# A change to a kernel

A Trainium2 kernel in Tile for eight cores. Each change is traced through the code before it is run; then its result is given, and at the end why.

## The inputs

From the reference program:

~~~python
kernel_name = 'mk_conv_seq_d2_conv_nchw256_6929dd'
~~~

The reference program's inputs, by name, type and shape, before any split over the cores:

~~~text
x: bfloat16 [4, 256, 64, 64]
L0_conv_Wq: bfloat16 [64, 256]
L0_conv_bq: bfloat16 [64]
L0_conv_Wk: bfloat16 [64, 256]
L0_conv_bk: bfloat16 [64]
L0_conv_Wv: bfloat16 [64, 256]
L0_conv_bv: bfloat16 [64]
L0_conv_Wo: bfloat16 [256, 64]
L0_conv_bo: bfloat16 [256]
L0_conv_gamma: bfloat16 [1]
L1_conv_Wq: bfloat16 [32, 256]
L1_conv_bq: bfloat16 [32]
L1_conv_Wk: bfloat16 [32, 256]
L1_conv_bk: bfloat16 [32]
L1_conv_Wv: bfloat16 [256, 256]
L1_conv_bv: bfloat16 [256]
L1_conv_gamma: bfloat16 [1]
~~~

## The kernel

This version passes the check below.

~~~python
import concourse.bass as bass
import concourse.tile as tile
from concourse import mybir
from concourse.libnrt import PhysicalAddress, get_dma_mask_from_physical, logical_to_physical_core_id
_DT = mybir.dt
_AF = mybir.ActivationFunctionType
_ALU = mybir.AluOpType
_AX = mybir.AxisListType
_GROUPS = [9, 9, 6, 5, 3]
_SLOW = 3
_CH = [4, 4, 5, 2, 1]
_NCH = len(_CH)
def input_shard_spec():
    return {"x": (("core_a", "core_b"), None, None, None)}
def _phys(arm, rank):
    base = arm.logical - arm.logical % 8
    return logical_to_physical_core_id(base + rank, arm.node_id_4, trn_type="TRN2")
def _mask(arm, rank):
    return get_dma_mask_from_physical(arm.pa.phys, _phys(arm, rank))
def kernel(tc, ins, outs):
    nc = tc.nc
    bf, f16, f32 = _DT.bfloat16, _DT.float16, _DT.float32
    POOL, SP = mybir.EngineType.Pool, mybir.EngineType.SP
    g = lambda n: ins[n]
    out = outs[0].rearrange("b (t p) h w -> b p t (h w)", p=128)
    PE, ACT, DVE = mybir.EngineType.PE, mybir.EngineType.Activation, mybir.EngineType.DVE
    RO = bass.bass_isa.ReduceOp
    with (
        tc.sbuf_pool(name="const", bufs=1) as cp,
        tc.sbuf_pool(name="ework", bufs=28) as ep,
        tc.sbuf_pool(name="small", bufs=4) as sp,
        tc.sbuf_pool(name="vw", bufs=2) as vp,
        tc.tile_pool(name="dram", bufs=1, space=bass.MemoryType.DRAM) as dp,
    ):
        X = cp.tile([128, 2, 4096], bf, name="X")
        ST = cp.tile([128, 2], f32, name="ST")
        SR = cp.tile([128, 2], f32, name="SR")
        XT = [cp.tile([128, 512], f16, name=f"XT{i}") for i in range(2)]
        RX = [cp.tile([128, 512], f16, name=f"RX{i}") for i in range(2)]
        ORX = [cp.tile([128, 7, 2, 128 * n], bf, name=f"ORX{i}") for i, n in enumerate(_CH)]
        OUT = [cp.tile([128, 2, 128 * n], bf, name=f"OUT{i}") for i, n in enumerate(_CH)]
        NR = cp.tile([128, 64], f32, name="NR")
        SS = cp.tile([128, 64], f32, name="SS")
        Wt = cp.tile([128, 64], f32, name="Wt")
        ACC = cp.tile([128, 1024], f32, name="ACC")
        QV = cp.tile([128, 8192], f16, name="QV", tag="QV")
        Q0 = QV[:, 0:4096]
        V0 = QV[:, 4096:8192].bitcast(f32).rearrange("p (t c) -> p t c", c=64)
        K0 = cp.tile([128, 2, 512], f16, name="K0")
        WqT = cp.tile([128, 2, 128], bf, name="WqT")
        WkT = cp.tile([128, 2, 64], bf, name="WkT")
        WvT = cp.tile([128, 2, 64], bf, name="WvT")
        WvT1 = cp.tile([128, 2, 256], bf, name="WvT1")
        Wq1T = cp.tile([128, 2, 128], bf, name="Wq1T")
        Wk1T = cp.tile([128, 2, 64], bf, name="Wk1T")
        WoT = cp.tile([128, 256], f16, name="WoT")
        GH = cp.tile([128, 448], f16, name="GH")
        GL = cp.tile([128, 192], f16, name="GL")
        GF = cp.tile([64, 192], f32, name="GF")
        B1 = cp.tile([128, 4], f32, name="B1")
        Q1 = cp.tile([128, 2048], f16, name="Q1")
        K1 = cp.tile([128, 2048], f16, name="K1")
        V1 = cp.tile([128, 32, 258], bf, name="V1")
        with (
            tc.collective(
                replica_groups=[list(range(8))],
                shared_outs=[SR[:], RX[0][:], RX[1][:], *[o[:] for o in ORX]], sems=3 + _NCH,
            ) as cc,
            tc.psum_pool(name="psum", bufs=1, reuse_waits="tile") as pp,
            tc.manual_schedule(engines={PE, ACT, DVE, SP}),
        ):
            def ps(dtype=f32, n=1024):
                return pp.tile([128, n], dtype, name="ps", tag="ps", bufs=3)
            def acc_tile(i):
                return pp.tile([128, 512], f32, name=f"acc{i}", tag=f"acc{i}", bufs=1)
            h = nc.sync.partition_id() % 2
            xv = g("x")[0].rearrange("(t p) h w -> p t (h w)", p=128)
            W = cp.tile([128, 256], bf, name="Wqk")
            SA = cp.tile([128, 1], bf, name="SA")
            col = lambda n: g(n)[:].rearrange("(p o) -> p o", o=1)
            nc.scalar.dma_start(out=W[0:64, :], in_=g("L0_conv_Wq")[:, :])
            nc.scalar.dma_start(out=W[64:128, :], in_=g("L0_conv_Wk")[:, :])
            nc.scalar.dma_start(out=SA[64:128, :], in_=col("L0_conv_bk"))
            nc.scalar.dma_start(out=SA[0:64, :], in_=col("L0_conv_bq"))
            warm = sp.tile([128, 1], f32, name="warm")
            nc.vector.memset(warm[:], 0.0)
            nc.scalar.activation(warm[:], warm[:], _AF.Exp)
            for half in range(2):
                off = h * 2048 if half == 0 else (1 - h) * 2048
                for c in range(2):
                    for ct in range(2):
                        nc.sync.dma_start(
                            out=X[:, ct, half * 2048 + c * 1024 : half * 2048 + (c + 1) * 1024],
                            in_=xv[:, ct, bass.ds(off + c * 1024, 1024)],
                        )
            Wv = cp.tile([64, 256], bf, name="Wv")
            nc.sync.dma_start(out=Wv[:], in_=g("L0_conv_Wv")[:, :])
            SB = cp.tile([128, 8], bf, name="SB")
            SF0 = cp.tile([128, 2], f32, name="SF0")
            SF = cp.tile([128, 8], f32, name="SF")
            ident = cp.tile([128, 128], bf, name="ident")
            nc.gpsimd.memset(ident[:], 0.0)
            nc.gpsimd.affine_select(
                out=ident[:], in_=ident[:], compare_op=_ALU.not_equal, fill=1.0, base=0,
                pattern=[[-1, 128]], channel_multiplier=1,
            )
            BV = cp.tile([128, 64], bf, name="BV")
            nc.gpsimd.dma_start(out=BV[:], in_=g("L0_conv_bv")[:].partition_broadcast(128))
            nc.vector.memset(SB[:], 0.0)
            for r in (0, 64):
                nc.vector.memset(SB[r + 32 : r + 34, 1:2], 1.0)
                nc.vector.memset(SB[r + 32 : r + 33, 1:2], 256.0)
                nc.gpsimd.dma_start(out=SB[r : r + 32, 0:1], in_=col("L1_conv_bq"))
                nc.gpsimd.dma_start(out=SB[r : r + 32, 1:2], in_=col("L1_conv_bk"))
            nc.gpsimd.dma_start(out=SB[:, 2:4], in_=g("L0_conv_bo")[:].rearrange("(t p) -> p t", p=128))
            nc.gpsimd.dma_start(out=SB[:, 4:6], in_=g("L1_conv_bv")[:].rearrange("(t p) -> p t", p=128))
            nc.gpsimd.dma_start(out=SB[:, 6:7], in_=g("L0_conv_gamma")[:].partition_broadcast(128))
            nc.gpsimd.dma_start(out=SB[:, 7:8], in_=g("L1_conv_gamma")[:].partition_broadcast(128))
            Wo = cp.tile([128, 2, 64], bf, name="Wo")
            nc.sync.dma_start(out=Wo[:], in_=g("L0_conv_Wo")[:, :].rearrange("(t p) c -> p t c", p=128))
            W1 = cp.tile([64, 256], bf, name="W1")
            nc.sync.dma_start(out=W1[0:32, :], in_=g("L1_conv_Wq")[:, :])
            nc.sync.dma_start(out=W1[32:64, :], in_=g("L1_conv_Wk")[:, :])
            Wv1 = cp.tile([128, 2, 256], bf, name="Wv1")
            nc.sync.dma_start(out=Wv1[:], in_=g("L1_conv_Wv")[:, :].rearrange("(t p) c -> p t c", p=128))
            g0, g1 = SF[:, 6:7], SF[:, 7:8]
            for ct in range(2):
                p = ps(bf, 256)
                nc.tensor.transpose(p[:, 0:128], W[:, ct * 128 : (ct + 1) * 128], ident[:])
                nc.vector.tensor_copy(WkT[:, ct, :], p[:, 64:128])
                nc.scalar.copy(WqT[:, ct, 0:64], p[:, 0:64])
                nc.scalar.copy(WqT[:, ct, 64:128], p[:, 0:64])
            turn = [0]
            def scratch(dtype=f32):
                turn[0] ^= 1
                s = acc_tile(turn[0])[:]
                return s if dtype == f32 else s.bitcast(dtype)
            def kproj(ch):
                p = scratch()
                for ct in range(2):
                    for s in range(2):
                        nc.tensor.matmul(
                            p[64 * s : 64 * s + 64, :], WkT[:, ct, :],
                            X[:, ct, ch * 1024 + s * 512 : ch * 1024 + s * 512 + 512],
                            start=ct == 0, stop=ct == 1,
                        )
                if ch == 0:
                    b = ps(n=2)
                    for o in range(2):
                        for r in (0, 64):
                            nc.tensor.matmul(b[r : r + 64, o : o + 1], ident[:, 64 * o : 64 * o + 64], SA[:], start=True, stop=True)
                yield
                if ch == 0:
                    nc.vector.tensor_copy(SF0[:], b[:])
                    nc.vector.tensor_scalar(K0[:, ch, :], p, SF0[:, 1:2], None, op0=_ALU.add)
                else:
                    nc.scalar.activation(K0[:, ch, :], p, _AF.Identity, bias=SF0[:, 1:2])
            def qproj(c):
                p = scratch()
                for ct in range(2):
                    nc.tensor.matmul(p, WqT[:, ct, :], X[:, ct, c * 512 : (c + 1) * 512], start=ct == 0, stop=ct == 1)
                yield
                for a, b in ((0, 128), (128, 512)) if c == 0 else ((0, 512),):
                    nc.scalar.activation(Q0[:, c * 512 + a : c * 512 + b], p[:, a:b], _AF.Identity, bias=SF0[:, 0:1])
            def wvt():
                p = scratch(bf)
                for ct in range(2):
                    nc.tensor.transpose(p[:, ct * 64 : ct * 64 + 64], Wv[:, ct * 128 : (ct + 1) * 128], ident[0:64, 0:64])
                yield
                nc.scalar.copy(WvT[:].rearrange("p a b -> p (a b)"), p[:, 0:128])
            def vproj(t0):
                p = scratch()
                for k in range(8):
                    for ct in range(2):
                        nc.tensor.matmul(
                            p[:, k * 64 : k * 64 + 64], X[:, ct, (t0 + k) * 128 : (t0 + k + 1) * 128], WvT[:, ct, :],
                            start=ct == 0, stop=ct == 1,
                        )
                yield
                nc.vector.tensor_tensor(
                    V0[:, t0 : t0 + 8, :], p.rearrange("p (k c) -> p k c", k=8),
                    BV[:].unsqueeze(1).to_broadcast([128, 8, 64]), op=_ALU.add,
                )
            def prep0():
                nc.vector.memset(Wq1T[:], 0.0)
                nc.vector.memset(Wk1T[:], 0.0)
                nc.vector.memset(V1[:, :, 256:257], 1.0)
                nc.vector.tensor_copy(SF[:], SB[:])
            def prep_a(ct):
                p = scratch(bf)
                nc.tensor.transpose(p[:, 0:64], W1[:, ct * 128 : (ct + 1) * 128], ident[0:64, 0:64])
                for et in range(2):
                    nc.tensor.transpose(p[:, 128 + et * 128 : 256 + et * 128], Wv1[:, et, ct * 128 : (ct + 1) * 128], ident[:])
                nc.tensor.transpose(p[0:64, 512:640], Wo[:, ct, :], ident[:])
                yield
                for r in (0, 64):
                    nc.scalar.copy(Wq1T[:, ct, r : r + 32], p[:, 0:32])
                nc.scalar.copy(Wk1T[:, ct, 0:32], p[:, 32:64])
                nc.scalar.copy(WvT1[:, ct, :], p[:, 128:384])
                nc.scalar.activation(WoT[0:64, ct * 128 : (ct + 1) * 128], p[0:64, 512:640], _AF.Identity, scale=g0[0:64])
                if ct == 1:
                    nc.sync.dma_start(out=WoT[64:128, :], in_=WoT[0:64, :])
            def prep_b():
                p = scratch()
                for ct in range(2):
                    nc.tensor.matmul(p[0:64, 0:128], Wo[:, ct, :], Wq1T[:, ct, :], start=ct == 0, stop=ct == 1)
                for ct in range(2):
                    nc.tensor.matmul(p[0:64, 128:192], Wo[:, ct, :], Wk1T[:, ct, :], start=ct == 0, stop=ct == 1)
                for ct in range(2):
                    nc.tensor.matmul(p[0:64, 192:448], Wo[:, ct, :], WvT1[:, ct, :], start=ct == 0, stop=ct == 1)
                yield
                nc.scalar.activation(GF[:], p[0:64, 0:192], _AF.Identity, scale=g0[0:64])
                nc.scalar.activation(GH[0:64, :], p[0:64, 0:448], _AF.Identity, scale=g0[0:64])
                nc.sync.dma_start(out=GH[64:128, :], in_=GH[0:64, :])
            def prep_c():
                p = scratch()
                for ct in range(2):
                    nc.tensor.matmul(p[:, 0:1], Wq1T[:, ct, :], SB[:, 2 + ct : 3 + ct], start=ct == 0, stop=ct == 1)
                for r in range(2):
                    for ct in range(2):
                        nc.tensor.matmul(p[64 * r : 64 * r + 64, 1:2], Wk1T[:, ct, :], SB[:, 2 + ct : 3 + ct], start=ct == 0, stop=ct == 1)
                for et in range(2):
                    for ct in range(2):
                        nc.tensor.matmul(p[:, 2 + et : 3 + et], WvT1[:, ct, et * 128 : et * 128 + 128], SB[:, 2 + ct : 3 + ct], start=ct == 0, stop=ct == 1)
                yield
                nc.vector.tensor_tensor(GL[0:64, :], GF[:], GH[0:64, 0:192], op=_ALU.subtract)
                nc.sync.dma_start(out=GL[64:128, :], in_=GL[0:64, :])
                nc.vector.scalar_tensor_tensor(B1[:, 0:2], p[:, 0:2], g0, SF[:, 0:2], op0=_ALU.mult, op1=_ALU.add)
                nc.vector.scalar_tensor_tensor(B1[:, 2:4], p[:, 2:4], g0, SF[:, 4:6], op0=_ALU.mult, op1=_ALU.add)
                nc.vector.tensor_scalar(B1[:, 2:4], B1[:, 2:4], g1, None, op0=_ALU.mult)
                nc.vector.scalar_tensor_tensor(B1[:, 2:4], SF[:, 2:4], g0, B1[:, 2:4], op0=_ALU.mult, op1=_ALU.add)
            est = {}
            eps = {}
            def energy0(c):
                t, ch = c // 2, c % 2
                p = eps[c] = ps()
                for s in range(2):
                    nc.tensor.matmul(
                        p[:, s * 512 : (s + 1) * 512], Q0[64 * s : 64 * s + 64, t * 128 : (t + 1) * 128],
                        K0[64 * s : 64 * s + 64, ch, :], start=True, stop=True,
                    )
            def softmax0(c):
                e = est[c] = ep.tile([128, 1024], f16, name="E", tag="E")
                p = eps.pop(c)
                nc.vector.tensor_reduce(NR[:, c : c + 1], p[:], op=_ALU.max, axis=_AX.X, negate=True)
                nc.scalar.activation(e[:], p[:], _AF.Exp, bias=NR[:, c : c + 1], accum_out=SS[:, c : c + 1])
            state = {}
            class Group:
                def __init__(self, t0, t1, first):
                    self.t0, self.t1, self.first = t0, t1, first
                    self.nb, self.sl = t1 - t0, slice(2 * t0, 2 * t1)
                    self.acc = None
                    self.slow = False
                def s0(self):
                    gm = sp.tile([128, 1], f32, name="gm")
                    nc.vector.tensor_reduce(gm[:], NR[:, self.sl], op=_ALU.min, axis=_AX.X, negate=not self.slow)
                    if not self.first:
                        if self.slow:
                            nc.vector.tensor_tensor(gm[:], gm[:], state["nm"][:], op=_ALU.min)
                        else:
                            nc.vector.scalar_tensor_tensor(
                                gm[:], state["nm"][:], -1.0, gm[:], op0=_ALU.mult, op1=_ALU.max
                            )
                    if self.slow:
                        d = dp.tile([128], f32, name=f"gmd{self.t0}")
                        self.gb = sp.tile([128, 128], f32, name="gb")
                        nc.sync.dma_start(out=d[:].rearrange("(p o) -> p o", o=1), in_=gm[:])
                        nc.sync.dma_start(out=self.gb[:], in_=d[:].partition_broadcast(128))
                    else:
                        self.mr = sp.tile([128, 1], f32, name="mr")
                        nc.gpsimd.partition_all_reduce(self.mr[:], gm[:], 128, RO.max)
                def s1(self):
                    self.nm = sp.tile([128, 1], f32, name="nm")
                    if self.slow:
                        nc.vector.tensor_reduce(self.nm[:], self.gb[:], op=_ALU.min, axis=_AX.X)
                    else:
                        nc.vector.tensor_scalar(self.nm[:], self.mr[:], -1.0, None, op0=_ALU.mult)
                    sl = slice(0, 64) if self.t1 == 32 else self.sl
                    nc.scalar.activation(Wt[:, sl], NR[:, sl], _AF.Exp, bias=self.nm[:], scale=-1.0)
                    self.vw = vp.tile([128, 9, 2, 64], f16, name="vw")
                    if not self.first:
                        self.al = sp.tile([128, 1], f32, name="al")
                        nc.scalar.activation(self.al[:], state["nm"][:], _AF.Exp, bias=self.nm[:], scale=-1.0)
                    state["nm"] = self.nm
                def s2(self, a, b):
                    n = b - a
                    (nc.gpsimd if self.slow else nc.vector).tensor_tensor(
                        self.vw[:, a:b, :, :],
                        V0[:, self.t0 + a : self.t0 + b, :].unsqueeze(2).to_broadcast([128, n, 2, 64]),
                        Wt[:, 2 * (self.t0 + a) : 2 * (self.t0 + b)].rearrange("p (t c) -> p t c", c=2)
                        .unsqueeze(3).to_broadcast([128, n, 2, 64]),
                        op=_ALU.mult,
                    )
                def av(self, j):
                    if j == 0:
                        self.acc = [acc_tile(0), acc_tile(1)]
                    e, ch = est.pop(2 * self.t0 + j), j % 2
                    for s in range(2):
                        nc.tensor.matmul(
                            self.acc[ch][64 * s : 64 * s + 64, :], self.vw[:, j // 2, ch, :],
                            e[:, s * 512 : (s + 1) * 512], start=j < 2, stop=j >= 2 * self.nb - 2,
                        )
                def s4(self, chs=(0, 1)):
                    for ch in chs:
                        a = ACC[:, ch * 512 : (ch + 1) * 512]
                        if self.first:
                            nc.scalar.copy(a, self.acc[ch][:])
                        else:
                            nc.vector.scalar_tensor_tensor(a, a, self.al[:], self.acc[ch][:], op0=_ALU.mult, op1=_ALU.add)
            todo = {}
            def at(c, f, *a):
                todo.setdefault(c, []).append((f, a))
            def start(f, *a):
                r = f(*a)
                if r is not None:
                    next(r)
                    flying.append([r, 2 if f is vproj else 1])
            def finish():
                for e in list(flying):
                    e[1] -= 1
                    if e[1] == 0:
                        flying.remove(e)
                        for _ in e[0]:
                            pass
            flying = []
            extra = [
                (qproj, 1), (wvt,), (prep0,), (vproj, 0), None, (qproj, 2), (prep_a, 0), (prep_a, 1), (vproj, 8), None,
                (qproj, 3), (prep_b,), (vproj, 16), None, (prep_c,), (qproj, 4), (vproj, 24), None, (qproj, 5),
                (qproj, 6), (qproj, 7),
            ]
            for i, e in enumerate(extra):
                if e:
                    at(i + 1, start, *e)
            start(kproj, 0)
            start(qproj, 0)
            finish()
            start(kproj, 1)
            energy0(0)
            finish()
            energy0(1)
            groups = []
            t0 = 0
            for n in _GROUPS:
                groups.append(Group(t0, t0 + n, t0 == 0))
                t0 += n
            ready = {}
            for G in groups[:_SLOW]:
                G.slow = True
                cl = 2 * G.t1 - 1
                at(cl, G.s0)
                at(cl + 5, G.s1)
                m = (G.nb + 1) // 2
                at(cl + 6, G.s2, 0, m)
                at(cl + 6, G.s2, m, G.nb)
                ready[cl + 8] = G
            for G in groups[_SLOW:-1]:
                cl = 2 * G.t1 - 1
                at(cl, G.s0)
                at(cl + 1, G.s1)
                m = (G.nb + 1) // 2
                d = 2 if cl > 45 else 3
                at(cl + d, G.s2, 0, m)
                at(cl + d + 1, G.s2, m, G.nb)
                ready[cl + d + 1] = G
            avq, done = [], []
            def avs(n):
                for _ in range(n):
                    if not avq or done:
                        return
                    G, j = avq.pop(0)
                    G.av(j)
                    if j == 2 * G.nb - 1:
                        done.append(G)
            for c in range(64):
                if 0 < c < 62:
                    energy0(c + 2)
                softmax0(c)
                finish()
                if c == 0:
                    energy0(2)
                if done:
                    done.pop().s4()
                avs(2 if c % 2 or c >= 44 else 1)
                for f, a in todo.pop(c, []):
                    f(*a)
                if c in ready:
                    G = ready.pop(c)
                    avq += [(G, j) for j in range(2 * G.nb)]
            L = groups[-1]
            L.s0()
            for c in sorted(todo):
                for f, a in todo[c]:
                    f(*a)
            for c in sorted(ready):
                G = ready[c]
                avq += [(G, j) for j in range(2 * G.nb)]
            avs(8)
            G = done.pop()
            assert not avq
            def kx(cs):
                p = ps()
                for i, c in enumerate(cs):
                    for ct in range(2):
                        for hf in range(2):
                            jc = hf * 4 + c
                            nc.tensor.matmul(
                                p[64 * hf : 64 * hf + 64, i * 512 : (i + 1) * 512], Wk1T[:, ct, :],
                                X[:, ct, jc * 512 : (jc + 1) * 512], start=ct == 0, stop=False,
                            )
                return p
            def qx(cs):
                p = ps()
                for i, c in enumerate(cs):
                    for ct in range(2):
                        nc.tensor.matmul(
                            p[:, i * 512 : (i + 1) * 512], Wq1T[:, ct, :], X[:, ct, c * 512 : (c + 1) * 512],
                            start=ct == 0, stop=False,
                        )
                return p
            def att(jc):
                s = jc % 2
                return (XT if jc < 4 else RX)[jc % 4 // 2][64 * s : 64 * s + 64, :], slice(64 * s, 64 * s + 64)
            def ka(p, cs, hf):
                for w, last in ((GH, False), (GL, True)):
                    for i, c in enumerate(cs):
                        a, r = att(hf * 4 + c)
                        nc.tensor.matmul(
                            p[64 * hf : 64 * hf + 64, i * 512 : (i + 1) * 512], w[r, 128:192], a, start=False, stop=last
                        )
            def qa(p, cs):
                for w, last in ((GH, False), (GL, True)):
                    for i, c in enumerate(cs):
                        a, r = att(c)
                        nc.tensor.matmul(p[:, i * 512 : (i + 1) * 512], w[r, 0:128], a, start=False, stop=last)
            def qevac(p, cs):
                nc.scalar.activation(Q1[:, cs[0] * 512 : (cs[-1] + 1) * 512], p[:], _AF.Identity, bias=B1[:, 0:1])
            HELD = (0, 1)
            def vx(jc):
                p = ps()
                for k in range(4):
                    j = jc * 4 + k
                    for ct in range(2):
                        nc.tensor.matmul(
                            p[:, k * 256 : (k + 1) * 256], X[:, ct, j * 128 : (j + 1) * 128], WvT1[:, ct, :],
                            start=k % 2 == 0 and ct == 0, stop=k % 2 == 1 and ct == 1,
                        )
                return p
            vps = [vx(jc) for jc in HELD]
            L.s1()
            for jc, p in zip(HELD, vps):
                nc.scalar.activation(
                    V1[:, jc * 4 : jc * 4 + 4, 0:256].bitcast(f16), p[:].rearrange("p (k c) -> p k c", k=4),
                    _AF.Identity, scale=g1,
                )
            wa = sp.tile([128, 64], f32, name="wa")
            gs = sp.tile([128, 1], f32, name="gs")
            nc.vector.tensor_tensor(wa[:], Wt[:], SS[:], op=_ALU.mult)
            nc.vector.tensor_reduce(gs[:], wa[:], op=_ALU.add, axis=_AX.X)
            nc.gpsimd.partition_all_reduce(ST[:, 1:2], gs[:], 128, RO.add)
            nc.vector.tensor_copy(ST[:, 0:1], L.nm[:])
            L.s2(0, L.nb)
            G.s4()
            for j in range(2 * L.nb):
                L.av(j)
            kp01 = kx((0, 1))
            qp01 = qx((0, 1))
            kp23 = kx((2, 3))
            nmask = {}
            def swap(dst, src, sem):
                for arm in tc.SwitchCoreId([POOL]):
                    rank = arm.logical % 8
                    pa = PhysicalAddress.from_phys(_phys(arm, rank ^ 1), node_id=arm.node_id_4)
                    m = _mask(arm, rank ^ 1)
                    nmask[sem] = bin(m).count("1")
                    cc.remote_dma(
                        dst, src, remote_sem=cc.sems[sem], pid=pa.pnc, routing_id=pa.rid, dma_engine_mask=m
                    )
            def swapped(dst, sem):
                cc.wait_inc(cc.sems[sem], nmask[sem], acquire=[dst])
            swap(SR[:], ST[:], 0)
            swapped(SR[:], 0)
            fo = sp.tile([128, 8], f32, name="fo")
            nc.vector.tensor_tensor(fo[:, 0:1], ST[:, 0:1], SR[:, 0:1], op=_ALU.min)
            nc.scalar.activation(fo[:, 1:2], ST[:, 0:1], _AF.Exp, bias=fo[:, 0:1], scale=-1.0)
            nc.scalar.activation(fo[:, 2:3], SR[:, 0:1], _AF.Exp, bias=fo[:, 0:1], scale=-1.0)
            nc.vector.tensor_tensor(fo[:, 3:4], fo[:, 1:2], ST[:, 1:2], op=_ALU.mult)
            nc.vector.scalar_tensor_tensor(fo[:, 4:5], SR[:, 1:2], fo[:, 2:3], fo[:, 3:4], op0=_ALU.mult, op1=_ALU.add)
            nc.vector.reciprocal(fo[:, 5:6], fo[:, 4:5])
            nc.vector.tensor_tensor(fo[:, 6:7], fo[:, 5:6], fo[:, 1:2], op=_ALU.mult)
            nc.vector.tensor_tensor(fo[:, 7:8], fo[:, 6:7], L.al[:], op=_ALU.mult)
            nc.scalar.activation(ACC[:, 512:1024], ACC[:, 512:1024], _AF.Identity, scale=fo[:, 7:8])
            nc.vector.tensor_scalar(ACC[:, 0:512], ACC[:, 0:512], fo[:, 7:8], None, op0=_ALU.mult)
            for i in range(2):
                nc.vector.scalar_tensor_tensor(
                    XT[i][:], L.acc[i][:], fo[:, 6:7], ACC[:, i * 512 : (i + 1) * 512], op0=_ALU.mult, op1=_ALU.add
                )
                swap(RX[i][:], XT[i][:], 1 + i)
            swapped(RX[0][:], 1)
            swapped(RX[1][:], 2)
            def send(c):
                for arm in tc.SwitchCoreId([POOL]):
                    rank = arm.logical % 8
                    if rank:
                        pa = PhysicalAddress.from_phys(_phys(arm, 0), node_id=arm.node_id_4)
                        cc.remote_dma(
                            ORX[c][:, rank - 1, :, :], OUT[c][:], remote_sem=cc.sems[3 + c],
                            pid=pa.pnc, routing_id=pa.rid, dma_engine_mask=_mask(arm, 0),
                        )
            def write(c):
                i0 = 128 * sum(_CH[:c])
                n = 128 * _CH[c]
                for arm in tc.SwitchCoreId([POOL, SP]):
                    rank = arm.logical % 8
                    if rank == 0:
                        for r in range(8):
                            if r == 1:
                                k = sum(
                                    bin(get_dma_mask_from_physical(_phys(arm, q), arm.pa.phys)).count("1")
                                    for q in range(1, 8)
                                )
                                cc.wait_inc(cc.sems[3 + c], k, acquire=[ORX[c][:]])
                            src = OUT[c][:] if r == 0 else ORX[c][:, r - 1, :, :]
                            lo = (r % 2) * 2048 + i0
                            nc.sync.dma_start(out=out[r // 2][:, :, lo : lo + n], in_=src)
            RES = cp.tile([128, 2, 2048], f32, name="RES", tag="QV")
            def res1(c, ct):
                a, r = att(c)
                p = ps(n=512)[:]
                nc.tensor.matmul(p, WoT[r, ct * 128 : (ct + 1) * 128], a, start=True, stop=True)
                sl = slice(c * 512, (c + 1) * 512)
                nc.vector.scalar_tensor_tensor(RES[:, ct, sl], p, B1[:, 2 + ct : 3 + ct], X[:, ct, sl], op0=_ALU.add, op1=_ALU.add)
            def vpair(jc, parts=(0, 1)):
                halves = []
                for i in parts:
                    if i == 0:
                        banks = [acc_tile(n)[:] for n in range(2)]
                    else:
                        p = ps()
                        banks = [p[:, 0:512], p[:, 512:1024]]
                    halves.append((jc + i, banks, [banks[k // 2][:, k % 2 * 256 : k % 2 * 256 + 256] for k in range(4)]))
                for c, _, o in halves:
                    if c in HELD:
                        continue
                    for k in range(4):
                        j = c * 4 + k
                        for ct in range(2):
                            nc.tensor.matmul(
                                o[k], X[:, ct, j * 128 : (j + 1) * 128], WvT1[:, ct, :],
                                start=k % 2 == 0 and ct == 0, stop=False,
                            )
                for k in range(4):
                    for c, _, o in halves:
                        a, r = att(c)
                        nc.tensor.matmul(
                            o[k], a[:, k * 128 : (k + 1) * 128], GH[r, 192:448],
                            start=c in HELD and k % 2 == 0, stop=k % 2 == 1,
                        )
                for c, banks, _ in halves:
                    for i, bank in enumerate(banks):
                        v = V1[:, c * 4 + 2 * i : c * 4 + 2 * i + 2, 0:256]
                        src = bank.rearrange("p (k c) -> p k c", k=2)
                        if c in HELD:
                            nc.vector.scalar_tensor_tensor(v, src, g1, v.bitcast(f16), op0=_ALU.mult, op1=_ALU.add)
                        else:
                            nc.scalar.activation(v, src, _AF.Identity, scale=g1)
            mxt = {}
            def rmax(u):
                ib, k = u // 4, u % 4
                if k == 0:
                    mxt[ib] = sp.tile([128, 4], f32, name="mx")
                p = ps()
                for hf in range(2):
                    r = slice(64 * hf, 64 * hf + 64)
                    nc.tensor.matmul(
                        p[:, hf * 512 : (hf + 1) * 512], Q1[r, ib * 128 : (ib + 1) * 128],
                        K1[r, k * 512 : (k + 1) * 512], start=True, stop=True,
                    )
                nc.vector.tensor_reduce(mxt[ib][:, k : k + 1], p[:], op=_ALU.max, axis=_AX.X)
                if k == 3:
                    nm = sp.tile([128, 1], f32, name="nm1")
                    hl = sp.tile([128, 2], f16, name="hl")
                    nc.vector.tensor_reduce(nm[:], mxt[ib][:], op=_ALU.max, axis=_AX.X, negate=True)
                    nc.vector.tensor_scalar(hl[:, 0:1], nm[:], 1.0 / 256, None, op0=_ALU.mult)
                    nc.vector.scalar_tensor_tensor(hl[:, 1:2], hl[:, 0:1], -256.0, nm[:], op0=_ALU.mult, op1=_ALU.add)
                    for r in (32, 96):
                        for q in range(2):
                            nc.sync.dma_start(out=Q1[r + q : r + q + 1, ib * 128 : (ib + 1) * 128], in_=hl[:, q : q + 1])
            ex = {}
            def expo(k):
                ig, jq = k // 4, k % 4
                e = ex[k] = ep.tile([128, 8, 128], bf, name="E1", tag="E")
                p = ps()
                for q in range(4):
                    for hf in range(2):
                        r = slice(64 * hf, 64 * hf + 64)
                        nc.tensor.matmul(
                            p[:, (hf * 4 + q) * 128 : (hf * 4 + q + 1) * 128],
                            K1[r, (4 * jq + q) * 128 : (4 * jq + q + 1) * 128], Q1[r, ig * 128 : (ig + 1) * 128],
                            start=True, stop=True,
                        )
                nc.scalar.activation(e[:].rearrange("p a b -> p (a b)"), p[:], _AF.Exp)
            acc1 = {}
            def av1(k):
                ig, jq = k // 4, k % 4
                e = ex.pop(k)
                if jq == 0:
                    acc1[ig] = acc_tile(ig % 2)
                for b in range(8):
                    nc.tensor.matmul(
                        acc1[ig][:, 0:257], e[:, b, :], V1[:, b // 4 * 16 + 4 * jq + b % 4, 0:257],
                        start=jq == 0 and b == 0, stop=jq == 3 and b == 7,
                    )
            ons = {}
            def norm1(ig):
                rs = sp.tile([128, 1], f32, name="rs")
                on = ons[ig] = sp.tile([128, 256], bf, name="on")
                nc.vector.reciprocal(rs[:], acc1[ig][:, 256:257])
                nc.scalar.activation(on[:], acc1[ig][:, 0:256], _AF.Identity, scale=rs[:])
            def fin1(ig):
                on = ons.pop(ig)
                p = acc1.pop(ig)[:, 320:448].bitcast(bf)
                for ct in range(2):
                    nc.tensor.transpose(p[:, ct * 128 : (ct + 1) * 128], on[:, ct * 128 : (ct + 1) * 128], ident[:])
                c = next(i for i in range(_NCH) if ig < sum(_CH[: i + 1]))
                b = ig - sum(_CH[:c])
                nc.vector.tensor_tensor(
                    OUT[c][:, :, b * 128 : (b + 1) * 128],
                    p.rearrange("p (t n) -> p t n", t=2), RES[:, :, ig * 128 : (ig + 1) * 128], op=_ALU.add,
                )
                return c if ig + 1 == sum(_CH[: c + 1]) else None
            def kevac(p, cs):
                nc.scalar.activation(K1[:, cs[0] * 512 : (cs[-1] + 1) * 512], p[:], _AF.Identity, bias=B1[:, 1:2])
            qa(qp01, (0, 1))
            qevac(qp01, (0, 1))
            ka(kp01, (0, 1), 0)
            ka(kp23, (2, 3), 0)
            q23 = [acc_tile(i) for i in range(2)]
            for i in range(2):
                for ct in range(2):
                    nc.tensor.matmul(q23[i][:], Wq1T[:, ct, :], X[:, ct, (2 + i) * 512 : (3 + i) * 512], start=ct == 0, stop=False)
            ka(kp01, (0, 1), 1)
            nc.vector.tensor_scalar(K1[:, 0:1024], kp01[:], B1[:, 1:2], None, op0=_ALU.add)
            for w, last in ((GH, False), (GL, True)):
                for i in range(2):
                    a, r = att(2 + i)
                    nc.tensor.matmul(q23[i][:], w[r, 0:128], a, start=False, stop=last)
            for i in range(2):
                nc.scalar.activation(Q1[:, (2 + i) * 512 : (3 + i) * 512], q23[i][:], _AF.Identity, bias=B1[:, 0:1])
            ka(kp23, (2, 3), 1)
            nc.scalar.activation(K1[:, 1024:2048], kp23[:], _AF.Identity, bias=B1[:, 1:2])
            resq = [(c, ct) for c in range(4) for ct in range(2)]
            rmax(0)
            vpair(0)
            rmax(1)
            vpair(2)
            rmax(2)
            rmax(3)
            vpair(4)
            rmax(4)
            rmax(5)
            vpair(6)
            rmax(6)
            rmax(7)
            LEAD = 8
            late = []
            for k in range(64 + 2):
                if k < 64:
                    expo(k)
                    if LEAD + k < 64:
                        rmax(LEAD + k)
                    if resq and k % 2 == 1:
                        res1(*resq.pop(0))
                if k >= 1 and k - 1 < 64:
                    av1(k - 1)
                    if (k - 1) % 4 == 3:
                        norm1((k - 1) // 4)
                if k >= 2 and (k - 2) % 4 == 3:
                    c = fin1((k - 2) // 4)
                    if c is not None:
                        send(c)
                        late.append((k + 12, c))
                if late and k >= late[0][0]:
                    write(late.pop(0)[1])
            for _, c in late:
                write(c)
~~~

## The check

Each version is built for the chip and then run in the instruction-level simulator with its race detector on. The run must end, and the outputs must be finite and agree with the reference within bounds. A version can fail by a data race, a semaphore race, a deadlock, NaN or inf, wrong values, a read of memory that it has not written, or a refusal by the build. The simulator fills memory that was never written with NaN and refuses most reads of bytes that still belong to an earlier tile. Tile gives a tile its slot at its first write; tiles of one tag take their slots in the order in which the code first writes them, while other ready work may be reordered; a deadlock over slots is found when the kernel is built. The race detector takes semaphore waits and drains, with what follows from them, as order. Queue order serves between TensorE's matmuls and transposes, except in the row-tile case below; on another engine it does not order a compute instruction's write after an earlier compute instruction's read, whatever the distance. It also counts as data races, when nothing orders them, two engines on one PSUM bank and 32-partition quadrant, reads included; two matmuls from different row tiles of one tiling mode into one bank and quadrant; and two Pool instructions in which different Q7 cores both read or both write the same 16 partitions, the cores being counted from each operand's start partition. A wait on an engine's compute instruction covers its earlier compute instructions. Most reads of SBUF or PSUM bytes last written under another tensor's name are refused, padding included.

## Change 1, to the kernel above

~~~diff
--- before.py
+++ after.py
@@ -434,7 +434,7 @@
                         nc.tensor.matmul(p[:, i * 512 : (i + 1) * 512], w[r, 0:128], a, start=False, stop=last)
             def qevac(p, cs):
                 nc.scalar.activation(Q1[:, cs[0] * 512 : (cs[-1] + 1) * 512], p[:], _AF.Identity, bias=B1[:, 0:1])
-            HELD = (0, 1)
+            HELD = (6, 7)
             def vx(jc):
                 p = ps()
                 for k in range(4):
@@ -529,10 +529,10 @@
                 nc.tensor.matmul(p, WoT[r, ct * 128 : (ct + 1) * 128], a, start=True, stop=True)
                 sl = slice(c * 512, (c + 1) * 512)
                 nc.vector.scalar_tensor_tensor(RES[:, ct, sl], p, B1[:, 2 + ct : 3 + ct], X[:, ct, sl], op0=_ALU.add, op1=_ALU.add)
-            def vpair(jc, parts=(0, 1)):
+            def vpair(jc, mid=None, acc=True):
                 halves = []
-                for i in parts:
-                    if i == 0:
+                for i in range(2):
+                    if i == 0 and acc:
                         banks = [acc_tile(n)[:] for n in range(2)]
                     else:
                         p = ps()
@@ -548,6 +548,8 @@
                                 o[k], X[:, ct, j * 128 : (j + 1) * 128], WvT1[:, ct, :],
                                 start=k % 2 == 0 and ct == 0, stop=False,
                             )
+                    if mid and c == jc:
+                        mid()
                 for k in range(4):
                     for c, _, o in halves:
                         a, r = att(c)
@@ -634,12 +636,12 @@
             qevac(qp01, (0, 1))
             ka(kp01, (0, 1), 0)
             ka(kp23, (2, 3), 0)
+            ka(kp01, (0, 1), 1)
+            nc.vector.tensor_scalar(K1[:, 0:1024], kp01[:], B1[:, 1:2], None, op0=_ALU.add)
             q23 = [acc_tile(i) for i in range(2)]
             for i in range(2):
                 for ct in range(2):
                     nc.tensor.matmul(q23[i][:], Wq1T[:, ct, :], X[:, ct, (2 + i) * 512 : (3 + i) * 512], start=ct == 0, stop=False)
-            ka(kp01, (0, 1), 1)
-            nc.vector.tensor_scalar(K1[:, 0:1024], kp01[:], B1[:, 1:2], None, op0=_ALU.add)
             for w, last in ((GH, False), (GL, True)):
                 for i in range(2):
                     a, r = att(2 + i)
@@ -650,25 +652,30 @@
             nc.scalar.activation(K1[:, 1024:2048], kp23[:], _AF.Identity, bias=B1[:, 1:2])
             resq = [(c, ct) for c in range(4) for ct in range(2)]
             rmax(0)
-            vpair(0)
             rmax(1)
+            vpair(0, mid=lambda: rmax(2))
+            rmax(3)
+            vpair(6, acc=False)
             vpair(2)
-            rmax(2)
-            rmax(3)
-            vpair(4)
-            rmax(4)
+            def first():
+                expo(0)
+                rmax(4)
+            vpair(4, mid=first)
+            expo(1)
             rmax(5)
-            vpair(6)
             rmax(6)
+            expo(2)
             rmax(7)
-            LEAD = 8
+            av1(0)
+            rmax(8)
+            LEAD = 6
             late = []
-            for k in range(64 + 2):
-                if k < 64:
+            for k in range(2, 64 + 2):
+                if 3 <= k < 64:
                     expo(k)
                     if LEAD + k < 64:
                         rmax(LEAD + k)
-                    if resq and k % 2 == 1:
+                    if resq and k % 2 == 1 and k > 4:
                         res1(*resq.pop(0))
                 if k >= 1 and k - 1 < 64:
                     av1(k - 1)
~~~

### Trace

1. The diff, in order.
 - `HELD` goes from `(0, 1)` to `(6, 7)`: `vx` then reads X blocks 24..31 and fills V1 slots 24..31, using two "ps" tiles.
 - `vpair` loses `parts` and gains `mid` and `acc`: acc0/acc1 or "ps" banks for half 0, "ps" for half 1.
 - A `mid()` call is added inside the X-matmul loop, after half `jc`.
 - `ka(kp01, (0, 1), 1)` and its DVE evacuation move ahead of the `q23` matmuls.
 - The lead-in is reordered: rmax 0..8, expo 0..2 and av1(0) come before the loop.
 - `LEAD` is 6, the loop starts at k=2, `expo` runs for `3 <= k < 64`, and `res1` needs `k > 4`.
 Semaphores are untouched.

2. HELD. `vx(6)` reads `X[:, ct, j * 128 : ...]` with j = 24..27 and `vx(7)` j = 28..31, ending at column 4096, the size of X. The evacuation writes `V1[:, jc * 4 : jc * 4 + 4, 0:256].bitcast(f16)`, slots 24..31 of 32. Does the held half meet its attention part? In `vpair(6)` both halves hit `continue`; the GH matmuls use `start=c in HELD and k % 2 == 0`, so each bank is begun at k=0 or k=2. `att(6)` gives RX[1] rows 0:64 and `att(7)` rows 64:128. DVE then adds `v.bitcast(f16)`, written by ACT under V1 itself. Blocks 0 and 1 now take the X path with `start=k % 2 == 0 and ct == 0`. Values close.

3. The start flags with two groups in one bank. For c not held, k=0 ct=0 starts and k=1 ct=0 does not. The Trainium skill's PSUM page says the first matmul clears the written bits of the whole bank and later matmuls overwrite where the bit is clear. Columns 256:512 are therefore overwritten first and then accumulated. Closed.

4. `vpair(6, acc=False)`: two "ps" tiles, first written by the GH matmuls in order c=6, c=7. Row tiles: c=6 contracts on rows 0:64 into its own two banks, c=7 on rows 64:128 into another tile's banks. No bank and quadrant gets two row tiles at once. Each operand is a PSUM source with an SBUF destination on DVE, with one PSUM tensor input. Closed.

5. `mid`. In `vpair(0, mid=lambda: rmax(2))`, half 0 has acc0/acc1; `p = ps()` for half 1 is called but not yet written. `rmax(2)` therefore first-writes its "ps" tile before half 1 does, and slots follow that order. Could a slot wait close into a cycle? The rmax tile is freed by its DVE `tensor_reduce`, which needs only those matmuls. The older "ps" tiles (kp01, qp01, kp23, rmax 0 and 1) are freed by DVE or ACT instructions issued earlier. In `vpair(4, mid=first)`, expo(0) and rmax(4) each take one slot, freed by Exp and by the reduce; half 5 takes the third or waits for one of those. ACT has expo(0)'s Exp before the vpair evacuation, and PE has its matmuls before the GH ones. No cycle.

6. The `q23` move. `ka(kp01, (0, 1), 1)` reads RX[0], acquired by `swapped(RX[0][:], 1)` earlier. Each kp01 bank keeps one row-tile parity: bank 0 rows 0:64, bank 1 rows 64:128; hf selects other output quadrants. acc0/acc1 were freed by the XT writes on DVE. K1 columns 0:1024 are written before rmax(0). Closed.

7. Lead-in reads. expo(0) reads `Q1[r, 0:128]` including rows 32, 33, 96, 97, which rmax(3) rewrites by DMA; rmax(3) precedes `vpair(6)`, so the write is traced first. expo(1) and expo(2) use the same ib. av1(0) reads V1 slots 0..3 and 16..19, from `vpair(0)` and `vpair(4)`, both earlier. acc_tile(0) follows the ACT evacuation of `vpair(4)`. Closed.

8. Loop counts.
 - expo: 0, 1, 2 before the loop, then 3..63. Complete.
 - rmax: 0..8 before it, then `LEAD + k` = 9 at k=3 up to 63 at k=57. Complete.
 - rmax(4·ig+3) against expo(4·ig): ig=1 needs rmax(7), which precedes the loop; ig=2 needs rmax(11) at k=5, used at k=8; ig=15 needs rmax(63) at k=57, used at k=60.
 - av1: 0 before it, then 1 at k=2 to 63 at k=64. norm1(0) is at k=4.
 All complete.

9. `res1`. `resq` is (0,0), (0,1), (1,0), ... and one is popped at `k % 2 == 1 and k > 4`, so k = 5, 7, 9, ..., 19. All eight run, but is each done before its reader? The reader is `fin1`, under `(k - 2) % 4 == 3`: k=5 gives `fin1(0)`, k=9 `fin1(1)`. `fin1(0)` reads `RES[:, :, ig * 128 : (ig + 1) * 128]`, both ct planes, columns 0:128.
 At k=5 the body first pops (0,0), writing `RES[:, 0, 0:512]`. Then av1(4) runs, then `fin1(0)`. `RES[:, 1, 0:512]` is written only by `res1(0, 1)`, at k=7. Before the change the pops at k=1 and k=3 gave both planes in time.

10. What lies in those bytes? `RES = cp.tile([128, 2, 2048], f32, name="RES", tag="QV")` with bufs=1 shares the slot of QV: 16384 bytes per partition for each. Plane ct=1 is bytes 8192..16383, exactly where `V0` (columns 4096:8192 of QV in f16) lies, written by `vproj` under QV. No other line writes RES, so plane 1 at `fin1(0)` still holds QV's bytes. Could the scheduler place `res1(0, 1)` earlier? PE, ACT and DVE are in `manual_schedule`, and both the RES write and the `fin1` add are DVE instructions in code order; a read traced before the write gets no dependency that would move it behind.

11. Later readers: `fin1(1)` at k=9 has (0,0), (0,1), (1,0); ig=1..3 need only c=0. `fin1(4)` at k=21 needs c=1, popped at k=9 and k=11. Only ig=0 is affected.

12. Weighing. Slots, banks, held values and counts close. The one fault is certain on every schedule: at k=5 the residual add of query block 0 reads RES plane 1, not yet written under RES and last written under QV. The check refuses such a read before any output can be compared. The forecast is a read of memory still holding another tile's data.

Verdict before the run: it reads memory that it has not written, or goes out of bounds (chance of passing: 3 in 100).

### Result

The version read memory that it had not written, or went out of bounds.

~~~text
concourse.bass_interp.WorkerFailure: Worker process crashed during simulation: 1 (exit code 1), 2 (exit code 1), 5 (exit code 1), 6 (exit code 1), 7 (exit code 1), 8 (exit code 1)
Worker 1 raised RuntimeError: Attempt to read data for sbuf tensor RES_2594 (id: 146) accessed memory that's potentially conflicting with
- QV_129 (line 46, id: 27)
(The other workers' errors are in this exception's `raised`, and on stderr.)
~~~

## Trying a fix

Steps 9 and 10 found it: RES_2594 (id 146) is plane 1 in `fin1(0)` at k=5, and QV_129 (line 46, id 27) last wrote those bytes. The guard `k > 4` delays `res1(0, 1)` to k=7; both planes must be written by k=5.

~~~diff
--- before.py
+++ after.py
@@ -676,5 +676,5 @@
                     if LEAD + k < 64:
                         rmax(LEAD + k)
-                    if resq and k % 2 == 1 and k > 4:
+                    if resq and k % 2 == 1:
                         res1(*resq.pop(0))
                 if k >= 1 and k - 1 < 64:
~~~

The pops now fall at k=3 and k=5, both before `fin1(0)` in the body of k=5, and the last at k=17; block c=1 is ready at k=9, long before `fin1(4)` at k=21. The count of tiles is unchanged; one "ps" tile moves to k=3, freed by its own DVE add. What remains is a second fault in the reordered lead-in that the refusal hid, which steps 2 to 8 make unlikely. Chance of passing: 90 in 100.

The patched version passed the check.

The message names only RES and QV; that the read is of plane 1 in `fin1(0)` follows from the code. The pass bears this out, since the patch changes only when the pops of `resq` run; the patched version was not run on a chip. The patch cures the fault. It gives up the part of the change that held the residual work back past k=4: all eight pops now come two iterations earlier, at k=3 to 17. The reordered lead-in and `LEAD = 6` stay, tested only together.

## Why change 1 failed

The rule, stated with the check, is that most reads of SBUF or PSUM bytes last written under another tensor's name are refused. The add in `fin1` is the only reader of RES in the code, and of its calls only `fin1(0)` came before a write that it needs. In the original kernel the pops at k=1 and k=3 kept both planes ahead of it.

A chip would be harmed by what the failing code does: the add would take old V0 values into channel half 1 of the first 128 output columns. The failing version was not run on a chip.

The trace in hindsight. The forecast was right. Step 9 decided it, by setting the pops at k=5 and k=7 against `fin1(0)` at k=5, and step 10 found QV's bytes beneath. Recounted: eight pops at k=5 to 19, 16384 bytes for each tensor, `fin1(4)` at k=21. Step 10's remark on tracing dependencies rests on the builder, whose code is not printed. The build, where a deadlock over slots is found, went through, which agrees with the slot steps; the lines of the bank steps are kept in the patched version, which passed. No second fault showed.

To carry over. When a loop's start or a guard delays queued writes into a tile, whether its slot is fresh or last held another tensor, list the iteration of each write and of the first reader, for every plane that the reader takes.
